# A change to a kernel

A Trainium2 kernel in raw Bass. Each change is traced through the code before it is run; then its result is given, and at the end why.

## The inputs

From the reference program:

~~~python
kernel_name = 'mk_vit_tower_d1_tok_img1024_r4_8304e5'
~~~

The reference program's inputs, by name, type and shape:

~~~text
x: float32 [32, 3, 128, 128]
L0_tok_W: float32 [768, 256]
L0_attn_W_qkv: float32 [256, 3072]
L0_attn_W_out: float32 [1024, 256]
L0_ffn_ln1_g: float32 [256]
L0_ffn_ln1_b: float32 [256]
L0_ffn_ln2_g: float32 [256]
L0_ffn_ln2_b: float32 [256]
L0_ffn_wq: float32 [256, 256]
L0_ffn_bq: float32 [256]
L0_ffn_wk: float32 [256, 256]
L0_ffn_bk: float32 [256]
L0_ffn_wv: float32 [256, 256]
L0_ffn_bv: float32 [256]
L0_ffn_wo: float32 [256, 256]
L0_ffn_bo: float32 [256]
L0_ffn_gate_w: float32 [256, 8]
L0_ffn_gate_b: float32 [8]
L0_ffn_w1: float32 [8, 256, 1024]
L0_ffn_b1: float32 [8, 1024]
L0_ffn_w2: float32 [8, 1024, 256]
L0_ffn_b2: float32 [8, 256]
~~~

## The kernel

This version passes the check below. Parts that the changes do not touch are left out, as marked.

~~~python
from contextlib import ExitStack
import concourse.bass as bass
from concourse import mybir
from concourse.alu_op_type import AluOpType as ALU
F32 = mybir.dt.float32
I32 = mybir.dt.int32
U32 = mybir.dt.uint32
ACT = mybir.ActivationFunctionType
AX_X = mybir.AxisListType.X
P = 128
IMAGES, CHANNELS, IMG, PATCH = 32, 3, 128, 16
GRID = IMG // PATCH
TOKENS = GRID * GRID
HID = 256
KH = HID // P
FEATURES = CHANNELS * PATCH * PATCH
FT = FEATURES // P
GROUP = 4
GROUPS = IMAGES // GROUP
GT = GROUP * TOKENS
FOLD = FEATURES // TOKENS
BANDS = GROUP * CHANNELS * GRID
FEATURE_LOADS = 16 * 2 * GROUP * CHANNELS
TILES = IMAGES * TOKENS // P
HEADS, D1, D2 = 16, 64, 16
PAIRS = HEADS // 2
HD = HEADS * D1
KO = HD // P
EXPERTS, FFN = 8, 1024
KF = FFN // P
# ... lines 31 to 33 left out
NOBODY = 2 * IMAGES * TOKENS
COLUMNS = {"ln1_g": 0, "ln1_b": 2, "ln2_g": 4, "ln2_b": 6, "bq": 8, "bk": 10, "bv": 12, "b1": 14}
ROWS = 14 + EXPERTS * KF
class Part:
    PHASES = {"start": "n", "first": "cn", "body": "cfn", "final": "cf", "last": "f"}
    def __init__(self, kind, i=None):
        self.kind = kind
        self.i = i
        phases = self.PHASES[kind]
        at = {"start": -1, "first": 0, "body": None if i is None else i + 1, "final": GROUPS - 1, "last": GROUPS}[kind]
        self.c = at if "c" in phases else None
        self.f = at - 1 if "f" in phases else None
        self.n = at + 1 if "n" in phases else None
class Ring:
    def __init__(self, nc, ctx, name, uses):
# ... lines 49 to 51 left out
        self.uses = {kind: [u for u in uses if u[1] in phases] for kind, phases in Part.PHASES.items()}
# ... lines 53 to 58 left out
    def _before(self, part, b, which):
        start, first, body, final = (self._count(kind, b)[which] for kind in ("start", "first", "body", "final"))
        return {
# ... lines 62 to 65 left out
            "last": start + first + (GROUPS - 2) * body + final,
# ... lines 67 to 70 left out
    def bank(self, part, step):
        return self.banks[self._where(part.kind, step) % 2]
# ... lines 73 to 76 left out
    def wait_full(self, engine, part, step):
        engine.wait_ge(self.full[self._where(part.kind, step) % 2], self._at(part, step, 0, 1))
    def wait_read(self, engine, part, step):
        engine.wait_ge(self.emptied[self._where(part.kind, step) % 2], self._at(part, step, 1, 1))
    def wait_read_in_previous(self, engine, part, step):
        tails = set()
        for kind in {"body": ("first", "body"), "final": ("body",), "last": ("final",)}[part.kind]:
            n = self._where(kind, step)
            tails.add((n % 2, self._count(kind, n % 2)[1] - self._count(kind, n % 2, n + 1)[1]))
# ... lines 86 to 89 left out
    def emptied_of(self, part, step):
        return self.emptied[self._where(part.kind, step) % 2]
def vit_tower(nc, x, tok_w, qkv_w, out_w, ln1_g, ln1_b, ln2_g, ln2_b, wq, bq, wk, bk, wv, bv, wo, bo,
              gate_w, gate_b, w1, b1, w2, b2, out):
    ctx = ExitStack()
    with ctx:
        def sb(name, shape, dt=F32, where=ctx):
            return where.enter_context(nc.sbuf_tensor(name, shape, dt))
        def sem(name):
            return ctx.enter_context(nc.semaphore(name))
        slot_rows = nc.dram_tensor("slot_rows", [SLOT_TILES * P, KEPT], F32, kind="Internal").ap()
        kept_all = sb("kept_all", [P, TILES, KEPT])
        logits_all = sb("logits_all", [P, TILES, EXPERTS])
        bo_row = sb("bo_row", [P, HID])
        gate_b_row = sb("gate_b_row", [P, EXPERTS])
        columns = sb("columns", [P, ROWS])
# ... lines 106 to 112 stand in the diff
        wait_carrier_pool = sb("wait_carrier_pool", [P, 4])
        iota_expert = sb("iota_expert", [P, EXPERTS])
        iota_tile = sb("iota_tile", [P, SLOT_TILES])
        iota_128 = sb("iota_128", [P, TILES])
        slot_of = sb("slot_of", [P, TILES], U32)
        expert_of = sb("expert_of", [P, SLOT_TILES], I32)
        def column(name, k, rows=slice(0, P)):
            return columns[rows, COLUMNS[name] + k:COLUMNS[name] + k + 1]
        tower = ExitStack()
        images_here = ExitStack()
        image_rows = sb("image_rows", [BANDS, PATCH, IMG], where=images_here)
        patch_rows = sb("patch_rows", [BANDS, GRID, PATCH, PATCH], where=images_here)
        images_here.close()
# ... lines 126 to 132 stand in the diff
        v_w = sb("v_w", [P, KH, HD], where=tower)
        out_w_sb = sb("out_w_sb", [P, KO, HID], where=tower)
# ... lines 135 to 154 stand in the diff
        u_bo = sb("u_bo", [P, 2, HID], where=tower)
        z1 = sb("z1", [P, 2, HID], where=tower)
# ... lines 157 to 163 stand in the diff
        vectors_here = ExitStack()
        vector_rows = sb("vector_rows", [ROWS, P], where=vectors_here)
        vectors_here.close()
        foT = sb("foT", [P, 2, KH, P], where=tower)
        x2 = sb("x2", [P, 2, HID], where=tower)
        small = {}
        for n in ("a", "u", "1", "2"):
            small[n] = (sb(f"stats_{n}", [P, 2, 6], where=tower), sb(f"moments_{n}", [P, 2, 2], where=tower),
                        sb(f"var_eps_{n}", [P, 2], where=tower), sb(f"rstd_{n}", [P, 2], where=tower))
        soft = {}
        for n in ("c", "f"):
            soft[n] = tuple(sb(f"{what}_{n}", [P, GROUP, PAIRS], where=tower) for what in ("max", "sum", "rsum"))
        tower.close()
        experts = ExitStack()
        expert_w = sb("expert_w", [P, EXPERTS, KH * FFN + KF * HID], where=experts)
# ... lines 179 to 202 left out
        turn = Ring(nc, ctx, "turn", [
# ... lines 204 to 206 left out
        proj = Ring(nc, ctx, "proj", [
            ("qk0", "c", 1), ("qk1", "c", 1), ("qk2", "c", 1), ("qk3", "c", 1), ("fqk0", "f", 1), ("fqk1", "f", 1),
            ("fv0", "f", 1), ("fv1", "f", 1), ("qk4", "c", 1), ("qk5", "c", 1), ("qk6", "c", 1), ("qk7", "c", 1), ("v00", "c", 1),
            ("v01", "c", 1), ("v10", "c", 1), ("v11", "c", 1), ("wo0", "f", 1), ("wo1", "f", 1), ("out0", "c", 1),
            ("gate0", "f", 1), ("gate1", "f", 1), ("tok0", "n", 1), ("tok1", "n", 1), ("out1", "c", 1)])
        score = Ring(nc, ctx, "score", [("fs0", "f", 1), ("fs1", "f", 1), ("fs2", "f", 1), ("fs3", "f", 1),
# ... lines 213 to 215 left out
        consts_made = sem("consts_made")
# ... lines 217 to 222 left out
        qkv_sorted = sem("qkv_sorted")
# ... lines 224 to 227 left out
        blocks_zero = sem("blocks_zero")
# ... lines 229 to 237 left out
        fq_heads_ready = sem("fq_heads_ready")
        softmax = {n: {s: sem(f"softmax_{n}_{s}") for s in ("max", "exp", "sum", "rsum", "probs")}
                   for n in ("c", "f")}
        residual_kept = sem("residual_kept")
# ... lines 242 to 264 left out
        expert_w1 = expert_w[:, :, 0:KH * FFN].rearrange("p e (k f) -> p e k f", k=KH)
        expert_w2 = expert_w[:, :, KH * FFN:].rearrange("p e (c h) -> p e c h", c=KF)
        by_token = features[:, 1:1 + GROUP * FEATURES].rearrange("p (n a) -> p n a", a=FOLD)
        def patches_of(n, half):
            at = n * PATCH * PATCH + 1 - half
            return (features[half * TOKENS:(half + 1) * TOKENS, at:at + PATCH * PATCH],
# ... lines 271 to 276 stand in the diff
            return per_group(FEATURE_LOADS, group, FEATURE_LOADS - FEATURE_LOADS // GROUP)
        block = ctx.enter_context(nc.Block())
        @block.sync
        def _(sync):
            def load_images(g):
                src = x[bass.ds(g * GROUP, GROUP)].rearrange("b c (i r) w -> (b c i) r w", i=GRID)
                sync.dma_start(image_rows[:], src).then_inc(image_landed, 16)
            def load_features(g, channels):
                sync.wait_ge(patch_rows_ready, g + 1)
                for n in channels:
                    for half in range(2):
                        sync.dma_start(*patches_of(n, half)).then_inc(features_landed, 16)
# ... lines 289 to 292 left out
            load_features(0, range((GROUP - 1) * CHANNELS))
            sync.dma_start(out_w_sb[:], out_w.rearrange("(c p) h -> p c h", p=P)).then_inc(out_w_landed, 16)
            def next_group(g):
                sync.wait_ge(image_used, g)
                load_images(g)
                load_features(g, range(GROUP * CHANNELS))
            next_group(1)
            sync.wait_ge(empty_row_made, 2)
            sync.dma_start(slot_rows.rearrange("(s p) h -> p s h", p=P),
                           empty_row[:].unsqueeze(1).broadcast_to([P, SLOT_TILES, KEPT])).then_inc(slots_cleared, 16)
            with sync.Fori(2, GROUPS) as g:
                next_group(g)
            def load_expert(e):
                sync.dma_start(expert_w1[:, e], w1[e].rearrange("(k p) f -> p k f", p=P))\
                    .then_inc(expert_landed[e], 16)
# ... lines 308 to 315 stand in the diff
            def load_slot_tile(s, buffer):
                sync.dma_start(slot_in[:, buffer], slot_rows[bass.ds(s * P, P), :]).then_inc(slot_in_landed[buffer], 16)
            def next_slot_tile(s, buffer):
                sync.wait_ge(slot_inT_full, s + 1)
                sync.wait_ge(slot_based, s + 1)
# ... lines 321 to 325 left out
            load_expert(EXPERTS - 1)
            with sync.Fori(0, (SLOT_TILES - 3) // 2) as pair:
                next_slot_tile(2 * pair, 0)
                next_slot_tile(2 * pair + 1, 1)
            next_slot_tile(SLOT_TILES - 3, 0)
        @block.gpsimd
# ... lines 332 to 338 stand in the diff
            pool.iota(iota_expert[:], pattern=[[1, EXPERTS]], base=0, channel_multiplier=0,
                      allow_small_or_imprecise_dtypes=True)
            pool.iota(iota_tile[:], pattern=[[1, SLOT_TILES]], base=0, channel_multiplier=0,
                      allow_small_or_imprecise_dtypes=True)
            pool.iota(iota_128[:], pattern=[[P, TILES]], base=0, channel_multiplier=0,
                      allow_small_or_imprecise_dtypes=True).then_inc(consts_made, 1)
            pool.wait_ge(consts_made, 1)
            pool.affine_select(out=identity[:], in_=identity[:], compare_op=ALU.not_equal, fill=1.0, base=0,
# ... lines 347 to 357 stand in the diff
            pool.memset(empty_row[:, 2 * HID:], float(NOBODY)).then_inc(empty_row_made, 1)
            pool.memset(fprobsT[:], 0.0)
            pool.memset(fv_heads[:], 0.0).then_inc(fv_heads_zero, 1)
            pool.wait_ge(patch_rows_ready, 1)
            for n in range((GROUP - 1) * CHANNELS, GROUP * CHANNELS):
                for half in range(2):
                    pool.dma_start(*patches_of(n, half)).then_inc(last_image_landed, 16)
            pool.wait_ge(qkv_landed, 32)
# ... lines 366 to 372 stand in the diff
                pool.wait_ge(norm[n]["moments"], per_group(2, group, 2))
                pool.tensor_tensor(var_eps[:], moments[:, :, 1], eps[:], ALU.add).then_inc(norm[n]["var_eps"], 1)
                pool.wait_ge(norm[n]["var_eps"], per_group(1, group, 1))
                pool.tensor_tensor(rstd[:], var_eps[:], minus_half[:], ALU.pow).then_inc(norm[n]["rstd"], 1)
            def scale_probs(n, tile, b, group):
                pool.wait_ge(softmax[n]["rsum"], per_group(GROUP, group, b + 1))
                rows = of_image(tile, b)
                pool.tensor_tensor(rows, rows, soft[n][2][:, b].unsqueeze(2).broadcast_to([P, PAIRS, TOKENS]),
                                   ALU.mult).then_inc(softmax[n]["probs"], 1)
            def bo_to_u(part):
                pool.wait_ge(norm["u"]["out"], per_group(2, part.f, 2))
                for j in range(2):
                    pool.tensor_tensor(u_bo[:, j], u[:, j], bo_row[:], ALU.add).then_inc(u_bo_ready, 1)
            def queries_by_head(part, images):
# ... lines 387 to 400 stand in the diff
                    pool.tensor_tensor(kept_all[:, bass.ds(part.f * 2 + j, 1), HID:2 * HID], h2[:, j:j + 1], x2[:, j:j + 1],
                                       ALU.add)\
                        .then_inc(residual_kept, 1)
            def keep_normed(part):
                for j in range(2):
                    pool.wait_ge(norm["2"]["out"], per_group(2, part.f, j + 1))
                    pool.tensor_copy(kept_all[:, bass.ds(part.f * 2 + j, 1), 0:HID], z2[:, j:j + 1]).then_inc(normed_kept, 1)
            def work(part):
# ... lines 409 to 419 left out
                if c is not None:
                    for b in range(GROUP):
# ... lines 422 to 428 left out
            work(Part("start"))
            for name, src in (("ln1_g", ln1_g), ("ln1_b", ln1_b), ("ln2_g", ln2_g), ("ln2_b", ln2_b),
                              ("bq", bq), ("bk", bk), ("bv", bv)):
                pool.dma_start(vector_rows[COLUMNS[name]:COLUMNS[name] + KH],
                               src.rearrange("(k p) -> k p", p=P)).then_inc(vectors_landed, 16)
# ... lines 434 to 437 left out
            for tile, src in ((wq_sb, wq), (wk_sb, wk), (wv_sb, wv), (wo_sb, wo), (gate_w_sb, gate_w)):
                pool.dma_start(tile[:], src.rearrange("(k p) h -> p k h", p=P)).then_inc(small_w_landed, 16)
            pool.wait_ge(rows_landed, 32)
            work(Part("first"))
            pool.wait_ge(slots_cleared, 16)
            with pool.Fori(0, GROUPS - 2) as i:
                work(Part("body", i))
            work(Part("final"))
            work(Part("last"))
# ... lines 447 to 457 left out
            def base(s, buffer, pair):
                e = pool.value_load(expert_of[0:1, bass.ds(s, 1)], min_val=0, max_val=EXPERTS - 1)
                pool.wait_ge(slot_in_landed[buffer], (pair + 1) * 16)
                pool.tensor_tensor(slot_base[:, buffer], slot_in[:, buffer, HID:2 * HID], b2_rows[:, bass.ds(e * HID, HID)],
                                   ALU.add)
                pool.tensor_copy(slot_token[:, buffer:buffer + 1], slot_in[:, buffer, 2 * HID:]).then_inc(slot_based, 1)
            def store(s, buffer):
                pool.wait_ge(slot_based, s + 1)
                pool.wait_ge(slot_out_ready, s + 1)
                pool.tensor_tensor(wait_carrier_pool[:, buffer:buffer + 1], eps[:, 0:1], eps[:, 0:1], ALU.add)
                pool.indirect_dma_start(out=out_rows,
                                        out_offset=bass.IndirectOffsetOnAxis(ap=slot_token[:, buffer:buffer + 1], axis=0),
                                        in_=slot_out[:], in_offset=None, bounds_check=IMAGES * TOKENS - 1,
                                        oob_is_err=False).then_inc(slot_out_stored, 16)
            pool.wait_ge(b2_landed, 16)
            base(0, 0, 0)
            pool.wait_ge(expert_landed[EXPERTS - 1], 32)
            pool.sem_inc(experts_resident, 1)
            base(1, 1, 0)
            store(0, 0)
            def slot_tile(s, buffer, pair):
                pool.wait_ge(slot_out_stored, 16 * s)
                pool.tensor_tensor(wait_carrier_pool[:, 2 + buffer:3 + buffer], eps[:, 0:1], eps[:, 0:1], ALU.add)
                base(s + 1, 1 - buffer, pair + 1)
# ... lines 482 to 489 left out
        def _(dve):
# ... lines 491 to 497 left out
            def normed(n, dst, src, group):
                dve.wait_ge(norm[n]["rstd"], per_group(1, group, 1))
                for j in range(2):
                    dve.tensor_scalar(dst[:, j], src[:, j], small[n][1][:, j, 0:1], small[n][3][:, j:j + 1],
                                      ALU.subtract, ALU.mult).then_inc(norm[n]["out"], 1)
            def minus_max(n, tile, b, part, step, group):
                score.wait_full(dve, part, step)
                scores = score.bank(part, step)[:].rearrange("p (h t) -> p h t", h=PAIRS)
                dve.tensor_reduce(soft[n][0][:, b], scores, AX_X, ALU.max).then_inc(softmax[n]["max"], 1)
                dve.wait_ge(softmax[n]["max"], per_group(GROUP, group, b + 1))
                dve.tensor_tensor(of_image(tile, b), scores,
                                  soft[n][0][:, b].unsqueeze(2).broadcast_to([P, PAIRS, TOKENS]), ALU.subtract)\
                    .then_inc(score.emptied_of(part, step), 1)
            def row_sums(n, tile, b, group):
                dve.wait_ge(softmax[n]["exp"], per_group(GROUP, group, b + 1))
                dve.tensor_reduce(soft[n][1][:, b], of_image(tile, b), AX_X, ALU.add)\
                    .then_inc(softmax[n]["sum"], 1)
                dve.wait_ge(softmax[n]["sum"], per_group(GROUP, group, b + 1))
                dve.reciprocal(soft[n][2][:, b], soft[n][1][:, b]).then_inc(softmax[n]["rsum"], 1)
            def from_ring(ring, part, step, dst, src):
                ring.wait_full(dve, part, step)
                dve.tensor_copy(dst, src(ring.bank(part, step))).then_inc(ring.emptied_of(part, step), 1)
# ... lines 520 to 527 stand in the diff
                dve.tensor_copy(patch_rows[:], image_rows[:].rearrange("p r (j w) -> p j r w", j=GRID))\
                    .then_inc(patch_rows_ready, 1)
            def qk_out(part, m):
# ... lines 531 to 540 stand in the diff
                dve.tensor_tensor(h2[:, j], proj.bank(part, f"out{j}")[:, 0:HID], h2[:, j], ALU.add)\
                    .then_inc(proj.emptied_of(part, f"out{j}"), 1)
            def work(part):
                c, f, n = part.c, part.f, part.n
                if f is not None:
                    proj.wait_read_in_previous(dve, part, "out1")
# ... lines 547 to 562 left out
                if f is not None:
                    proj.wait_full(dve, part, "fqk1")
                    bank = proj.bank(part, "fqk1")
                    dve.tensor_scalar(fq[:, 1], bank[:, 0:GT], column("bq", 1), None, ALU.add)
                    dve.tensor_scalar(fkT[:, 1], bank[:, GT:2 * GT], column("bk", 1), None, ALU.add)\
                        .then_inc(proj.emptied_of(part, "fqk1"), 1)
# ... lines 569 to 580 left out
                if f is not None:
                    odd_image_blocks(part, ("fpT00", "fpT01"), fprobsT)
                    minus_max("f", fprobs, 2, part, "fs2", f)
                    minus_max("f", fprobs, 3, part, "fs3", f)
# ... lines 585 to 602 left out
                if f is not None:
                    mix.wait_full(dve, part, "fo1")
                    for k in range(KH):
                        ins = dve.tensor_scalar(foT[:, 1, k], mix.bank(part, "fo1")[:, k * P:(k + 1) * P], column("bv", k),
                                                None, ALU.add)
                    ins.then_inc(mix.emptied_of(part, "fo1"), 1)
# ... lines 609 to 611 left out
                if f is not None:
                    for j in range(2):
                        dve.wait_ge(u_bo_ready, per_group(2, f, j + 1))
                        proj.wait_full(dve, part, f"wo{j}")
                        dve.tensor_tensor(x2[:, j], proj.bank(part, f"wo{j}")[:, 0:HID], u_bo[:, j], ALU.add)\
                            .then_inc(proj.emptied_of(part, f"wo{j}"), 1)
# ... lines 618 to 629 left out
                if f is not None:
                    for j in range(2):
                        proj.wait_full(dve, part, f"gate{j}")
                        dve.tensor_tensor(logits_all[:, bass.ds(f * 2 + j, 1)],
                                          proj.bank(part, f"gate{j}")[:, 0:EXPERTS].unsqueeze(1),
                                          gate_b_row[:].unsqueeze(1), ALU.add)\
                            .then_inc(proj.emptied_of(part, f"gate{j}"), 1)
# ... lines 637 to 644 left out
                    normed("a", z, h1, n)
                if c is not None:
                    h2_out(part, 1)
            by_patch(0)
            dve.wait_ge(qkv_landed, 32)
            by_kind = qkv_raw[:].rearrange("p k (m c s) -> p k s m c", m=PAIRS, s=3)
# ... lines 651 to 660 stand in the diff
            dve.wait_ge(rows_landed, 32)
            dve.wait_ge(columns_ready, 1)
            with dve.Fori(0, GROUPS - 2) as i:
                work(Part("body", i))
            work(Part("final"))
            work(Part("last"))
# ... lines 667 to 671 left out
            last = Part("last")
            for j in range(2):
                proj.wait_read(dve, last, f"gate{j}")
            dve.wait_ge(normed_kept, TILES)
            by_tile = [P, TILES, EXPERTS]
            ranks_of = iota_expert[:].unsqueeze(1).broadcast_to(by_tile)
            then(dve.tensor_reduce(r_max[:], logits_all[:], AX_X, ALU.max))
            then(dve.tensor_tensor(r_cand[:], logits_all[:], r_max[:].unsqueeze(2).broadcast_to(by_tile), ALU.is_lt))
            then(dve.scalar_tensor_tensor(r_cand[:], r_cand[:], float(EXPERTS), ranks_of, ALU.mult, ALU.add))
            then(dve.tensor_reduce(r_first[:], r_cand[:], AX_X, ALU.min))
            dve.tensor_tensor(chosen[:].rearrange("p e t -> p t e"), r_first[:].unsqueeze(2).broadcast_to(by_tile),
                              ranks_of, ALU.is_equal).then_inc(chosen_ready, 1)
            dve.wait_ge(ranks_ready, 2)
            ranks = score.banks[0][:, 0:EXPERTS * TILES].rearrange("p (e t) -> p e t", e=EXPERTS)
            totals = score.banks[1][:, 0:EXPERTS * TILES]
            totals_3d = totals.rearrange("p (e t) -> p e t", e=EXPERTS)
            flat = lambda tile: tile[:].rearrange("p e t -> p (e t)")
            then(dve.tensor_tensor_scan(flat(r_incl), ones[:], totals, 0.0, ALU.mult, ALU.add))
            then(dve.tensor_tensor(r_excl[:], r_incl[:], totals_3d, ALU.subtract))
            then(dve.tensor_reduce(r_count[:], totals_3d, AX_X, ALU.add))
            by_expert = [P, EXPERTS, TILES]
            then(dve.tensor_tensor(r_work[:], r_count[:].unsqueeze(2).broadcast_to(by_expert),
                                   iota_128[:].unsqueeze(1).broadcast_to(by_expert), ALU.is_gt))
            then(dve.tensor_reduce(r_tiles[:], r_work[:], AX_X, ALU.add))
            then(dve.tensor_tensor_scan(r_end[:], ones[:, 0:EXPERTS], r_tiles[:], 0.0, ALU.mult, ALU.add))
            then(dve.tensor_tensor(r_shift[:], r_end[:], r_tiles[:], ALU.subtract))
            then(dve.scalar_tensor_tensor(r_shift[:], r_shift[:], float(P), r_excl[:, :, 0], ALU.mult, ALU.subtract))
            then(dve.tensor_tensor(r_work[:], ranks, r_excl[:], ALU.add))
            then(dve.tensor_tensor(r_work[:], r_work[:], r_shift[:].unsqueeze(2).broadcast_to(by_expert), ALU.add))
            then(dve.tensor_tensor(r_work[:], r_work[:], chosen[:], ALU.mult))
            then(dve.tensor_reduce(r_slot[:], r_work[:].rearrange("p e t -> p t e"), AX_X, ALU.add))
            dve.tensor_copy(slot_of[:], r_slot[:]).then_inc(slots_ready, 1)
            by_slot = [P, SLOT_TILES, EXPERTS - 1]
            then(dve.tensor_tensor(r_ended[:], iota_tile[:].unsqueeze(2).broadcast_to(by_slot),
                                   r_end[:, 0:EXPERTS - 1].unsqueeze(1).broadcast_to(by_slot), ALU.is_ge))
            then(dve.tensor_reduce(r_expert[:], r_ended[:], AX_X, ALU.add))
# ... lines 708 to 711 left out
            def rows_in(s):
                turn_bank = turn.banks[0]
                dve.wait_ge(slot_inT_full, s + 1)
                for k in range(KH):
                    ins = dve.tensor_scalar(slot_inT[:, k], turn_bank[:, k * P:(k + 1) * P], column("ln2_g", k),
                                            column("ln2_b", k), ALU.mult, ALU.add)
# ... lines 718 to 723 left out
            def midT_half(s):
                dve.wait_ge(midT_full[1], s + 1)
                dve.wait_ge(b1_ready, s + 1)
                for n in range(KF // 2):
                    c = KF // 2 + n
                    ins = dve.tensor_scalar(midT[:, c], score.banks[1][:, n * P:(n + 1) * P], b1_now[:, c:c + 1], 0.0,
                                            ALU.add, ALU.max)
                ins.then_inc(midT_ready[1], 1)
            def rows_out(s, buffer, first=False):
# ... lines 733 to 736 left out
                dve.tensor_tensor(slot_out[:], mix.banks[0][:, 0:HID], slot_base[:, buffer], ALU.add)\
# ... lines 738 to 759 left out
        def _(act):
            def from_ring(ring, part, step, dst, src):
                ring.wait_full(act, part, step)
                act.activation(dst, src(ring.bank(part, step)), ACT.Copy).then_inc(ring.emptied_of(part, step), 1)
            def exps(n, tile, b, part, step, scale):
                score.wait_read(act, part, step)
                act.activation(of_image(tile, b), of_image(tile, b), ACT.Exp, scale=scale).then_inc(softmax[n]["exp"], 1)
# ... lines 767 to 784 stand in the diff
                    for j in range(2):
                        from_ring(turn, part, f"zT{j}", zT[:, :, j * P:(j + 1) * P],
                                  lambda bank: bank[:, 0:HID].rearrange("p (k t) -> p k t", k=KH))
                    qk_out(part, 0)
                    qk_out(part, 2)
                if f is not None:
                    turn.wait_full(act, part, "hnT")
                    for k in range(KH):
                        ins = act.activation(hnT[:, k], turn.bank(part, "hnT")[:, k * GT:(k + 1) * GT], ACT.Identity,
                                             scale=column("ln1_g", k), bias=column("ln1_b", k))
                    ins.then_inc(turn.emptied_of(part, "hnT"), 1)
                    proj.wait_full(act, part, "fqk0")
                    bank = proj.bank(part, "fqk0")
                    act.activation(fq[:, 0], bank[:, 0:GT], ACT.Identity, bias=column("bq", 0))
                    act.activation(fkT[:, 0], bank[:, GT:2 * GT], ACT.Identity, bias=column("bk", 0))\
                        .then_inc(proj.emptied_of(part, "fqk0"), 1)
                    for j in range(2):
                        proj.wait_full(act, part, f"fv{j}")
                        by_pair = proj.bank(part, f"fv{j}")[:, 0:HID].rearrange("p (g s d) -> p g s d", s=2, d=D2)
                        pairs = fv_heads[:, j].rearrange("p (g s) (r d) -> p g s r d", s=2, d=D2)
                        for side in range(2):
                            ins = act.activation(pairs[:, :, side, side], by_pair[:, :, side], ACT.Copy)
                        ins.then_inc(proj.emptied_of(part, f"fv{j}"), 1)
                if c is not None:
                    qk_out(part, 4)
                if f is not None:
                    exps("f", fprobs, 0, part, "fs0", D2 ** -0.5)
                if c is not None:
                    qk_out(part, 6)
                if f is not None:
                    exps("f", fprobs, 1, part, "fs1", D2 ** -0.5)
                if c is not None:
                    from_ring(proj, part, "v00", v_sb[:, 0, 0:512], lambda bank: bank[:])
                if f is not None:
                    even_image_blocks(part, ("fpT00", "fpT01"), fprobsT)
                    exps("f", fprobs, 2, part, "fs2", D2 ** -0.5)
                    exps("f", fprobs, 3, part, "fs3", D2 ** -0.5)
                if c is not None:
                    exps("c", probs, 0, part, "s0", D1 ** -0.5)
                    exps("c", probs, 1, part, "s1", D1 ** -0.5)
                if f is not None:
# ... lines 826 to 829 left out
                    ins.then_inc(mix.emptied_of(part, "fo0"), 1)
# ... lines 831 to 834 left out
                if c is not None:
                    exps("c", probs, 2, part, "s2", D1 ** -0.5)
                    exps("c", probs, 3, part, "s3", D1 ** -0.5)
# ... lines 838 to 841 left out
                if f is not None:
                    turn.wait_full(act, part, "z2T")
                    for k in range(KH):
                        ins = act.activation(hn2T[:, k], turn.bank(part, "z2T")[:, k * GT:(k + 1) * GT], ACT.Identity,
                                             scale=column("ln2_g", k), bias=column("ln2_b", k))
                    ins.then_inc(turn.emptied_of(part, "z2T"), 1)
                if c is not None:
                    if f is not None:
                        act.wait_ge(residual_kept, per_group(2, f, 2))
                    act.activation(h2[:], h1[:], ACT.Copy).then_inc(h1_moved, 1)
                    from_ring(mix, part, "o10", oT[:, 1, 0:KO // 2], lambda bank: bank[:].rearrange("p (a t) -> p a t", t=P))
                if n is not None:
                    if c is not None:
                        act.wait_ge(h1_moved, per_group(1, c, 1))
                    from_ring(proj, part, "tok0", h1[:, 0], lambda bank: bank[:, 0:HID])
            act.wait_ge(qkv_landed, 32)
            by_kind = qkv_raw[:].rearrange("p k (m c s) -> p k s m c", m=PAIRS, s=3)
# ... lines 859 to 865 stand in the diff
            with act.Fori(0, GROUPS - 2) as i:
                work(Part("body", i))
            work(Part("final"))
            work(Part("last"))
            def mid_half(s):
                act.wait_ge(mid_full[0], s + 1)
                act.activation(mid[:, 0:512], proj.banks[0][:], ACT.Copy).then_inc(mid_ready[0], 1)
            def midT_half(s):
                act.wait_ge(midT_full[0], s + 1)
                act.wait_ge(b1_ready, s + 1)
                for c in range(KF // 2):
                    ins = act.activation(midT[:, c], score.banks[0][:, c * P:(c + 1) * P], ACT.Relu, bias=b1_now[:, c:c + 1])
# ... lines 878 to 881 left out
                mid_half(s + 1)
            midT_half(SLOT_TILES - 1)
        @block.tensor
        def _(pe):
            def group_of(out_ap, pairs):
# ... lines 887 to 892 stand in the diff
                pe.wait_ge(features_landed, features_of(part.n))
                for j in range(2):
                    proj.wait_empty(pe, part, f"tok{j}")
                    group_of(proj.bank(part, f"tok{j}")[:, 0:HID],
                             [(by_token[:, j * P:(j + 1) * P, 2 * t], tok_w_sb[:, t]) for t in range(FT)])\
                        .then_inc(proj.full_of(part, f"tok{j}"), 1)
            def turn_rows(part, step, rows, ready, count):
                turn.wait_empty(pe, part, step)
                for j in range(2):
                    pe.wait_ge(ready, per_group(2, count, j + 1))
                    for k in range(KH):
                        ins = pe.transpose(turn.bank(part, step)[:, k * GT + j * P:k * GT + (j + 1) * P],
                                           rows[:, j, k * P:(k + 1) * P], identity[:])
                ins.then_inc(turn.full_of(part, step), 1)
            def turn_z(part):
                for j in range(2):
                    pe.wait_ge(norm["a"]["out"], per_group(2, part.c, j + 1))
                    turn.wait_empty(pe, part, f"zT{j}")
                    for k in range(KH):
                        ins = pe.transpose(turn.bank(part, f"zT{j}")[:, k * P:(k + 1) * P], z[:, j, k * P:(k + 1) * P],
                                           identity[:])
                        if (j, k) == (0, 0):
                            ins.then_inc(image_used, 1)
                    ins.then_inc(turn.full_of(part, f"zT{j}"), 1)
            def qk(part, m):
                step = f"qk{m}"
                if m == 0:
                    for j in range(2):
                        turn.wait_read(pe, part, f"zT{j}")
                proj.wait_empty(pe, part, step)
                for s in range(2):
                    ins = group_of(proj.bank(part, step)[:, s * GT:(s + 1) * GT],
                                   [(qk_w[:, k, m, s], zT[:, k]) for k in range(KH)])
                ins.then_inc(proj.full_of(part, step), 1)
            def values(part, j):
                for half in range(2):
                    step = f"v{j}{half}"
                    proj.wait_empty(pe, part, step)
                    for k in range(KH):
                        ins = pe.matmul(proj.bank(part, step)[:], zT[:, k, j * P:(j + 1) * P],
                                        v_w[:, k, half * 512:(half + 1) * 512], start=(k == 0), stop=(k == KH - 1))
                    ins.then_inc(proj.full_of(part, step), 1)
            def scores(part, b):
                if b == 0:
                    proj.wait_read(pe, part, "qk6")
# ... lines 938 to 957 stand in the diff
                for g in range(2):
                    step = f"{'f' if n == 'f' else ''}pT{j}{g}"
                    turn.wait_empty(pe, part, step)
                    for q in range(4):
                        m = 4 * g + q
                        ins = pe.transpose(turn.bank(part, step)[:, q * P:(q + 1) * P],
                                           tile[:, j, m].rearrange("p b t -> p (b t)"), identity[:])
                    ins.then_inc(turn.full_of(part, step), 1)
            def mix_values(part, j):
                for g in range(2):
                    turn.wait_read(pe, part, f"pT{j}{g}")
                    proj.wait_read(pe, part, f"v{j}{g}")
                for g in range(2):
                    step = f"o{j}{g}"
                    mix.wait_empty(pe, part, step)
                    for n in range(8):
                        h = 8 * g + n
                        rows = slice(h % 2 * D1, (h % 2 + 1) * D1)
                        ins = pe.matmul(mix.bank(part, step)[rows, n // 2 * P:(n // 2 + 1) * P],
                                        v_sb[:, j, h * D1:(h + 1) * D1], probsT[:, h], start=True, stop=True)
                    ins.then_inc(mix.full_of(part, step), 1)
            def fmix_values(part, j):
                for g in range(2):
                    turn.wait_read(pe, part, f"fpT{j}{g}")
# ... lines 982 to 984 left out
                for h in range(HEADS):
                    k, at = divmod(h * D2, P)
                    at -= at % (2 * D2)
                    ins = pe.matmul(mix.bank(part, step)[at:at + 2 * D2, k * P:(k + 1) * P], fv_heads[:, j, h],
# ... lines 989 to 1001 left out
            def fqkv(part):
                turn.wait_read(pe, part, "hnT")
                for m in range(KH):
                    proj.wait_empty(pe, part, f"fqk{m}")
                    for s, weights in enumerate((wq_sb, wk_sb)):
                        ins = group_of(proj.bank(part, f"fqk{m}")[:, s * GT:(s + 1) * GT],
                                       [(weights[:, k, m * P:(m + 1) * P], hnT[:, k]) for k in range(KH)])
                    ins.then_inc(proj.full_of(part, f"fqk{m}"), 1)
                for j in range(2):
                    proj.wait_empty(pe, part, f"fv{j}")
                    group_of(proj.bank(part, f"fv{j}")[:, 0:HID],
                             [(hnT[:, k, j * P:(j + 1) * P], wv_sb[:, k]) for k in range(KH)])\
                        .then_inc(proj.full_of(part, f"fv{j}"), 1)
            def gate(part):
                turn.wait_read(pe, part, "z2T")
# ... lines 1017 to 1021 left out
            def work(part):
# ... lines 1023 to 1081 left out
                    turn_rows(part, "z2T", z2, norm["2"]["out"], f)
                if c is not None:
                    mix_values(part, 1)
                if f is not None:
                    gate(part)
                if n is not None:
# ... lines 1088 to 1094 stand in the diff
            first = Part("first")
            work(first)
            for g in range(2):
                turn.wait_read(pe, first, f"pT1{g}")
            pe.wait_ge(vectors_landed, 128)
            pe.transpose(turn.banks[0][:, 0:ROWS], vector_rows[:], identity[0:ROWS, 0:ROWS]).then_inc(columns_turned, 1)
            pe.wait_ge(columns_ready, 1)
            pe.wait_ge(small_w_landed, 80)
            with pe.Fori(0, GROUPS - 2) as i:
                work(Part("body", i))
            work(Part("final"))
            work(Part("last"))
            pe.wait_ge(chosen_ready, 1)
            flat = chosen[:].rearrange("p e t -> p (e t)")
            pe.matmul(score.banks[0][:, 0:EXPERTS * TILES], earlier[:], flat, start=True, stop=True).then_inc(ranks_ready, 1)
            pe.matmul(score.banks[1][:, 0:EXPERTS * TILES], ones[:], flat, start=True, stop=True).then_inc(ranks_ready, 1)
# ... lines 1111 to 1113 left out
            def turn_in(s, buffer, pair):
                pe.wait_ge(slot_in_landed[buffer], (pair + 1) * 16)
                for k in range(KH):
                    ins = pe.transpose(turn.banks[0][:, k * P:(k + 1) * P], slot_in[:, buffer, k * P:(k + 1) * P],
                                       identity[:])
                ins.then_inc(slot_inT_full, 1)
            def up(s, e):
                pe.wait_ge(experts_resident, e + 1)
                pe.wait_ge(slot_inT_ready, s + 1)
                for half in range(2):
                    group_of(proj.banks[half][:],
                             [(slot_inT[:, k], expert_w[:, bass.ds(e, 1), k * FFN + half * 512:k * FFN + (half + 1) * 512])
                              for k in range(KH)]).then_inc(mid_full[half], 1)
            def turn_mid(s):
                for half in range(2):
                    pe.wait_ge(mid_ready[half], s + 1)
                    for n in range(KF // 2):
                        at = (half * KF // 2 + n) * P
                        ins = pe.transpose(score.banks[half][:, n * P:(n + 1) * P], mid[:, at:at + P], identity[:])
                    ins.then_inc(midT_full[half], 1)
            def down(s, e):
                for half in range(2):
                    pe.wait_ge(midT_ready[half], s + 1)
# ... lines 1137 to 1159 left out
def kernel(**inputs):
# ... lines 1161 to 1169 left out
    args.append(nc.dram_tensor("tower_out", (IMAGES, TOKENS, HID), F32, kind="ExternalOutput").ap())
# ... lines 1171 to 1173 left out
~~~

## The check

Each version is built for the chip and then run in the instruction-level simulator with its race detector on. The run must end, and the outputs must be finite and agree with the reference within bounds. A version can fail by a data race, a semaphore race, a deadlock, NaN or inf, wrong values, a read of memory that it has not written, or a refusal by the build. The simulator fills memory that was never written with NaN and refuses most reads of bytes that still belong to an earlier tile.

## Change 1, to the kernel above

~~~diff
--- before.py
+++ after.py
@@ -106,7 +106,8 @@
         identity = sb("identity", [P, P])
         earlier = sb("earlier", [P, P])
         ones = sb("ones", [P, P])
-        head_mask = sb("head_mask", [P, HEADS // KH])
+        head_of = sb("head_of", [P, HEADS // KH])
+        head_mask = sb("head_mask", [P, HEADS // KH // 2])
         minus_half = sb("minus_half", [P, 2])
         eps = sb("eps", [P, 2])
         wait_carrier = sb("wait_carrier", [P, 1])
@@ -126,7 +127,6 @@
         oT = sb("oT", [P, 2, KO, P], where=tower)
         probs = sb("probs", [P, 2, PAIRS, 2, TOKENS], where=tower)
         features = sb("features", [P, GROUP * FEATURES + 2], where=tower)
-        kT = sb("kT", [P, PAIRS, GT], where=tower)
         v_sb = sb("v_sb", [P, 2, HD], where=tower)
         tok_w_sb = sb("tok_w_sb", [P, FT, HID], where=tower)
         qk_w = sb("qk_w", [P, KH, PAIRS, 2, P], where=tower)
@@ -135,20 +135,21 @@
         raw_here = ExitStack()
         qkv_raw = sb("qkv_raw", [P, KH, 3 * HD], where=raw_here)
         raw_here.close()
-        q_diag = sb("q_diag", [P, PAIRS, GROUP, P], where=tower)
+        qkT = sb("qkT", [P, PAIRS, 2, GT], where=tower)
         probsT = sb("probsT", [P, HEADS, P], where=tower)
         h1 = sb("h1", [P, 2, HID], where=tower)
         z = sb("z", [P, 2, HID], where=tower)
         zT = sb("zT", [P, KH, GT], where=tower)
+        wq_sb = sb("wq_sb", [P, KH, HID], where=tower)
+        wk_sb = sb("wk_sb", [P, KH, HID], where=tower)
+        wv_sb = sb("wv_sb", [P, KH, HID], where=tower)
+        fq = sb("fq", [P, KH, GT], where=tower)
         h2 = sb("h2", [P, 2, HID], where=tower)
         fprobs = sb("fprobs", [P, 2, PAIRS, 2, TOKENS], where=tower)
         empty_here = ExitStack()
         empty_row = sb("empty_row", [P, KEPT], where=empty_here)
         empty_here.close()
-        fq_heads = sb("fq_heads", [P, 2, KH, HEADS // KH, TOKENS], where=tower)
-        wq_sb = sb("wq_sb", [P, KH, HID], where=tower)
-        wk_sb = sb("wk_sb", [P, KH, HID], where=tower)
-        wv_sb = sb("wv_sb", [P, KH, HID], where=tower)
+        fq_heads = sb("fq_heads", [P, GROUP, KH, HEADS // KH // 2, TOKENS], where=tower)
         wo_sb = sb("wo_sb", [P, KH, HID], where=tower)
         gate_w_sb = sb("gate_w_sb", [P, KH, EXPERTS], where=tower)
         u = sb("u", [P, 2, HID], where=tower)
@@ -157,7 +158,6 @@
         z2 = z1
         hnT = sb("hnT", [P, KH, GT], where=tower)
         hn2T = hnT
-        fq = sb("fq", [P, KH, GT], where=tower)
         fkT = sb("fkT", [P, KH, GT], where=tower)
         fv_heads = sb("fv_heads", [P, 2, HEADS, 2 * D2], where=tower)
         fprobsT = sb("fprobsT", [P, HEADS, P], where=tower)
@@ -271,6 +271,9 @@
                     patch_rows[n * GRID:(n + 1) * GRID].rearrange("p j r w -> p j (r w)"))
         def of_image(tile, b):
             return tile[:, b // 2, :, b % 2]
+        def heads_of(tile, step):
+            order = "p (g s m) t -> p g m s t" if step.startswith("f") else "p (g m s) t -> p g m s t"
+            return tile[:].rearrange(order, g=2, m=4)
         def per_group(per, group, done):
             return group * per + done
         def features_of(group):
@@ -308,8 +311,10 @@
                 sync.dma_start(expert_w2[:, e], w2[e].rearrange("(c p) h -> p c h", p=P))\
                     .then_inc(expert_landed[e], 16)
             proj.wait_read(sync, Part("final"), "out1")
-            for e in range(EXPERTS - 1):
+            for e in range(EXPERTS - 2):
                 load_expert(e)
+            score.wait_full(sync, Part("last"), "fs3")
+            load_expert(EXPERTS - 2)
             for j in range(2):
                 proj.wait_read(sync, Part("last"), f"gate{j}")
             sync.wait_ge(normed_kept, TILES)
@@ -332,7 +337,7 @@
         def _(pool):
             pool.memset(identity[:], 0.0)
             pool.memset(earlier[:], 1.0)
-            pool.memset(head_mask[:], 1.0)
+            pool.memset(head_of[:], 1.0)
             pool.memset(minus_half[:], -0.5)
             pool.memset(eps[:], EPS)
             pool.memset(ones[:], 1.0)
@@ -347,11 +352,14 @@
                                pattern=[[-1, P]], channel_multiplier=1)
             pool.affine_select(out=earlier[:], in_=earlier[:], compare_op=ALU.is_gt, fill=0.0, base=0,
                                pattern=[[1, P]], channel_multiplier=-1)
-            pool.affine_select(out=head_mask[:], in_=head_mask[:], compare_op=ALU.is_ge, fill=0.0, base=0,
+            pool.affine_select(out=head_of[:], in_=head_of[:], compare_op=ALU.is_ge, fill=0.0, base=0,
                                pattern=[[-D2, HEADS // KH]], channel_multiplier=1).then_inc(consts_made, 1)
             pool.wait_ge(consts_made, 2)
-            pool.affine_select(out=head_mask[:], in_=head_mask[:], compare_op=ALU.is_ge, fill=0.0, base=D2 - 1,
+            pool.affine_select(out=head_of[:], in_=head_of[:], compare_op=ALU.is_ge, fill=0.0, base=D2 - 1,
                                pattern=[[D2, HEADS // KH]], channel_multiplier=-1).then_inc(consts_made, 1)
+            pool.wait_ge(consts_made, 3)
+            pool.tensor_tensor(head_mask[:], head_of[:, 0:HEADS // KH // 2], head_of[:, HEADS // KH // 2:], ALU.add)\
+                .then_inc(consts_made, 1)
             pool.iota(kept_all[:, :, 2 * HID], pattern=[[P, TILES]], base=0, channel_multiplier=1,
                       allow_small_or_imprecise_dtypes=True)
             pool.memset(empty_row[:, 0:2 * HID], 0.0).then_inc(empty_row_made, 1)
@@ -366,7 +374,6 @@
             by_kind = qkv_raw[:].rearrange("p k (m c s) -> p k s m c", m=PAIRS, s=3)
             pool.tensor_copy(v_w[:, 1].rearrange("p (m c) -> p m c", m=PAIRS), by_kind[:, 1, 2]).then_inc(qkv_sorted, 1)
             pool.wait_ge(qkv_sorted, 3)
-            pool.memset(q_diag[:, PAIRS // 2:], 0.0)
             pool.memset(probsT[:], 0.0).then_inc(blocks_zero, 1)
             def root(n, group):
                 _, moments, var_eps, rstd = small[n]
@@ -387,14 +394,12 @@
                 for m in range(KH):
                     proj.wait_read(pool, part, f"fqk{m}")
                 for b in images:
-                    if b >= 2:
-                        score.wait_full(pool, part, f"fs{b - 2}")
                     for m in range(KH):
-                        pool.tensor_tensor(
-                            fq_heads[:, b % 2, m],
-                            fq[:, m, b * TOKENS:(b + 1) * TOKENS].unsqueeze(1).broadcast_to([P, HEADS // KH, TOKENS]),
-                            head_mask[:].unsqueeze(2).broadcast_to([P, HEADS // KH, TOKENS]),
-                            ALU.mult).then_inc(fq_heads_ready, 1)
+                        by_head = [P, HEADS // KH // 2, TOKENS]
+                        pool.tensor_tensor(fq_heads[:, b, m],
+                                           fq[:, m, b * TOKENS:(b + 1) * TOKENS].unsqueeze(1).broadcast_to(by_head),
+                                           head_mask[:].unsqueeze(2).broadcast_to(by_head),
+                                           ALU.mult).then_inc(fq_heads_ready, 1)
             def keep_residual(part):
                 for j in range(2):
                     proj.wait_read(pool, part, f"wo{j}")
@@ -520,8 +525,8 @@
             def odd_image_blocks(part, steps, dst):
                 for g, step in enumerate(steps):
                     turn.wait_full(dve, part, step)
-                    src = turn.bank(part, step)[TOKENS:P].rearrange("p (h t) -> p h t", h=8)
-                    dve.tensor_copy(dst[TOKENS:P, 8 * g:8 * g + 8, TOKENS:P], src)\
+                    dve.tensor_copy(heads_of(dst, step)[TOKENS:P, g, :, :, TOKENS:P],
+                                    turn.bank(part, step)[TOKENS:P].rearrange("p (m s t) -> p m s t", m=4, s=2))\
                         .then_inc(turn.emptied_of(part, step), 1)
             def by_patch(g):
                 dve.wait_ge(image_landed, 16 * (g + 1))
@@ -531,10 +536,7 @@
                 step = f"qk{m}"
                 proj.wait_full(dve, part, step)
                 bank = proj.bank(part, step)
-                for half in range(2):
-                    rows = slice(half * D1, (half + 1) * D1)
-                    dve.tensor_copy(q_diag[rows, m, :, rows], bank[rows, 0:GT].rearrange("p (b t) -> p b t", b=GROUP))
-                dve.tensor_copy(kT[:, m], bank[:, GT:2 * GT]).then_inc(proj.emptied_of(part, step), 1)
+                dve.tensor_copy(qkT[:, m].rearrange("p s t -> p (s t)"), bank[:]).then_inc(proj.emptied_of(part, step), 1)
             def h2_out(part, j):
                 proj.wait_full(dve, part, f"out{j}")
                 dve.wait_ge(h1_moved, per_group(1, part.c, 1))
@@ -651,10 +653,8 @@
             for s in range(2):
                 dve.tensor_copy(qk_w[:, 0, :, s], by_kind[:, 0, s])
             dve.tensor_copy(v_w[:, 0].rearrange("p (m c) -> p m c", m=PAIRS), by_kind[:, 0, 2]).then_inc(qkv_sorted, 1)
-            dve.wait_ge(qkv_sorted, 3)
-            dve.memset(q_diag[:, 0:PAIRS // 2], 0.0).then_inc(blocks_zero, 1)
             work(Part("start"))
-            dve.wait_ge(blocks_zero, 2)
+            dve.wait_ge(blocks_zero, 1)
             work(Part("first"))
             dve.wait_ge(columns_turned, 1)
             dve.tensor_copy(columns[:], turn.banks[0][:, 0:ROWS]).then_inc(columns_ready, 1)
@@ -767,18 +767,15 @@
             def even_image_blocks(part, steps, dst):
                 for g, step in enumerate(steps):
                     turn.wait_full(act, part, step)
-                    src = turn.bank(part, step)[0:TOKENS].rearrange("p (h t) -> p h t", h=8)
-                    act.activation(dst[0:TOKENS, 8 * g:8 * g + 8, 0:TOKENS], src, ACT.Copy)\
+                    act.activation(heads_of(dst, step)[0:TOKENS, g, :, :, 0:TOKENS],
+                                   turn.bank(part, step)[0:TOKENS].rearrange("p (m s t) -> p m s t", m=4, s=2), ACT.Copy)\
                         .then_inc(turn.emptied_of(part, step), 1)
             def qk_out(part, m):
                 step = f"qk{m}"
                 proj.wait_full(act, part, step)
                 bank = proj.bank(part, step)
-                for half in range(2):
-                    rows = slice(half * D1, (half + 1) * D1)
-                    act.activation(q_diag[rows, m, :, rows],
-                                   bank[rows, 0:GT].rearrange("p (b t) -> p b t", b=GROUP), ACT.Copy)
-                act.activation(kT[:, m], bank[:, GT:2 * GT], ACT.Copy).then_inc(proj.emptied_of(part, step), 1)
+                act.activation(qkT[:, m].rearrange("p s t -> p (s t)"), bank[:], ACT.Copy)\
+                    .then_inc(proj.emptied_of(part, step), 1)
             def work(part):
                 c, f, n = part.c, part.f, part.n
                 if c is not None:
@@ -859,7 +856,7 @@
             act.activation(qk_w[:, 1, :, 0], by_kind[:, 1, 0], ACT.Copy)
             act.activation(qk_w[:, 1, :, 1], by_kind[:, 1, 1], ACT.Copy).then_inc(qkv_sorted, 1)
             work(Part("start"))
-            act.wait_ge(blocks_zero, 2)
+            act.wait_ge(blocks_zero, 1)
             work(Part("first"))
             act.wait_ge(columns_ready, 1)
             act.wait_ge(fv_heads_zero, 1)
@@ -887,6 +884,8 @@
                 for n, (lhsT, rhs) in enumerate(pairs):
                     ins = pe.matmul(out_ap, lhsT, rhs, start=(n == 0), stop=(n == len(pairs) - 1))
                 return ins
+            def carry_wait(bank):
+                pe.matmul(bank[0:32, 0:2], identity[:, 0:32], identity[:, 0:2], start=True, stop=True)
             def tokens(part):
                 if part.kind == "start":
                     pe.wait_ge(last_image_landed, FEATURE_LOADS // GROUP)
@@ -938,20 +937,24 @@
                     proj.wait_read(pe, part, "qk7")
                 step = f"s{b}"
                 score.wait_empty(pe, part, step)
+                carry_wait(score.bank(part, step))
                 for m in range(PAIRS):
-                    ins = pe.matmul(score.bank(part, step)[:, m * TOKENS:(m + 1) * TOKENS], q_diag[:, m, b],
-                                    kT[:, m, b * TOKENS:(b + 1) * TOKENS], start=True, stop=True)
+                    for rows in (slice(0, D1), slice(D1, 2 * D1)):
+                        ins = pe.matmul(score.bank(part, step)[rows, m * TOKENS:(m + 1) * TOKENS],
+                                        qkT[rows, m, 0, b * TOKENS:(b + 1) * TOKENS],
+                                        qkT[rows, m, 1, b * TOKENS:(b + 1) * TOKENS], start=True, stop=True)
                 ins.then_inc(score.full_of(part, step), 1)
             def fscores(part, b):
                 pe.wait_ge(fq_heads_ready, per_group(GROUP * KH, part.f, KH * (b + 1)))
                 step = f"fs{b}"
                 score.wait_empty(pe, part, step)
+                carry_wait(score.bank(part, step))
                 for m in range(KH):
-                    for g in range(PAIRS // KH):
-                        at = (m * PAIRS // KH + g) * TOKENS
-                        ins = pe.matmul(score.bank(part, step)[:, at:at + TOKENS],
-                                        fq_heads[:, b % 2, m, 2 * g:2 * g + 2].rearrange("p h t -> p (h t)"),
-                                        fkT[:, m, b * TOKENS:(b + 1) * TOKENS], start=True, stop=True)
+                    for r in range(PAIRS // KH):
+                        at = (m * PAIRS // KH + r) * TOKENS
+                        for rows in (slice(0, P // 2), slice(P // 2, P)):
+                            ins = pe.matmul(score.bank(part, step)[rows, at:at + TOKENS], fq_heads[rows, b, m, r],
+                                            fkT[rows, m, b * TOKENS:(b + 1) * TOKENS], start=True, stop=True)
                 ins.then_inc(score.full_of(part, step), 1)
             def turn_probs(part, n, tile, j, group):
                 pe.wait_ge(softmax[n]["probs"], per_group(GROUP, group, 2 * j + 2))
@@ -1088,7 +1091,7 @@
                     tokens(part)
                 if c is not None:
                     out_proj(part, 1)
-            pe.wait_ge(consts_made, 3)
+            pe.wait_ge(consts_made, 4)
             pe.wait_ge(tok_w_landed, 16)
             work(Part("start"))
             pe.wait_ge(qkv_sorted, 3)
~~~

### Trace

1. The hunks, in order.
 - Constants: `head_of` [P,8] is new; `head_mask` shrinks to [P,4].
 - Tower: `kT` (8 KiB) goes and `q_diag` becomes `qkT` [P,8,2,256]. `wq_sb`, `wk_sb`, `wv_sb` and `fq` move ahead of `h2`. `fq_heads` becomes [P,4,2,4,64].
 - `heads_of` is new.
 - Sync: experts 0-5 load after `out1`, expert 6 after `fs3` is full.
 - Pool: the mask is built on `head_of`, with a fourth `consts_made` increment. The `q_diag` memset goes, and so does the `fs{b-2}` wait.
 - DVE and ACT: block copies use `heads_of`; `qk_out` is one copy. The DVE memset and its `qkv_sorted` wait go, and the `blocks_zero` waits become 1.
 - PE: `carry_wait` is added, the score matmuls are K=64 on row halves, and the `consts_made` wait is 4.

2. Layout from the tower base, KiB per partition. oT 0-8, probs 8-16, features 16-28 plus 8 bytes (what follows starts a few bytes later than given), v_sb 28-36, tok_w_sb 36-42, qk_w 42-58, v_w 58-66, out_w_sb 66-74, qkT 74-90, probsT 90-98, h1 98-100, z 100-102, zT 102-104, wq 104-106, wk 106-108, wv 108-110, fq 110-112, h2 112-114, fprobs 114-122, fq_heads 122-130, then wo_sb. The tower is 8 KiB smaller, so space is no concern.

3. Does `qkv_raw` overlay a buffer used too soon? Its size is 2·3072·4 = 24 KiB, 74-98, exactly qkT plus probsT. The first writers of qkT are `qk_out` on ACT and DVE in `work(first)`. Both wait for `blocks_zero` 1, whose only printed increment is now Pool's `probsT` memset, after `pool.wait_ge(qkv_sorted, 3)`. The three increments of `qkv_sorted` come after the raw reads of Pool, DVE and ACT. `work(start)` now runs on DVE without the removed wait; it touches h1 and z from 98 on, outside raw. The overlay is closed by that Pool wait.

4. Does lowering `blocks_zero` lose an order for `fprobsT`? Its memset is issued earlier on Pool than the increment, and that queue is FIFO with each core keeping its own partitions. DVE waits for the later increment. No printed wait for 2 remains.

5. `empty_row` lies at the head of fq_heads, 122 KiB on. fq_heads is first written when an f phase exists, that is in `body`. Pool waits for `slots_cleared` 16 before it, so the DMA that reads `empty_row` has finished.

6. `expert_w` is 16 KiB per expert. Experts 0-5 cover 0-96: oT up to part of probsT, all c or n buffers. At final `out1` read, PE has finished scores, `mix_values` and `out_proj`, so they are dead. Expert 6 covers 96-112: probsT tail, h1, z, zT, wq, wk, wv, fq. The last f phase still uses the last four. Does `fs3` full cover them? `fscores` for b=3 waits for `fq_heads_ready` 8 in its group, so Pool's eight reads of fq are complete. Those followed both fqk evacuations, so the writes of fq are complete too. `fqkv` issues the fqk and fv matmuls in one function, and fs3 cannot be issued ahead of its fqk producers without a deadlock. The Trainium skill's TensorE page says matmuls complete in program order, so wv is read out as well. h1 was copied to h2 before `h2_out`, hence before `out1`. Expert 7 covers 112-128 and still waits for the gates and `normed_kept`. The PE worklist itself is left out, but this dependence fixes the order.

7. The tensors behind `expert_w`, and the loads at lines 321-325, are left out. They alias late f buffers that moved by 6 or 8 KiB. Nothing printed shows a conflict or rules one out; this remains a residual risk.

8. Mask. Iota brings `consts_made` to 1, the first `head_of` select to 2, the second to 3, and the add to 4, each behind a wait for the preceding count. `head_of[p,h]` is 1 where p//16 = h. The sum gives `head_mask[p,r]` = 1 where (p//16)%4 = r. Could the later Pool read of it be unordered? PE waits for 4 before any work, and queries follow fqk reads, which follow PE.

9. Removed fs wait. Image b now has its own slot, for b = 0..3. Could Pool overwrite slot b of group f while PE reads group f-1? `queries_by_head` waits for this group's `fqk0` and `fqk1` reads. Their full signals come from PE after the old group's fscores. Closed for the first body trip (no old readers), a middle trip and the last. Increments remain 2 per image, matching `KH * (b + 1)`: 2, 4, 6, 8.

10. `qk_out`. The proj bank has 512 floats: q in 0:256, k in 256:512, both written by PE. `qkT[:, m]` flattened is 512. The first `scores` waits for reads of qk6 and qk7, one per proj bank; earlier same-bank reads are counted in those. Overwriting qkT in the next group needs a qk full signal, issued after the old scores. Clean.

11. c scores, m=0, b=0: rows 0:64 give head 0 at partitions 0:64, columns 0:64; rows 64:128 give head 1 at partitions 64:128. At m=7 the columns are 448:512. The full [128,512] bank is written, as `minus_max` reads it. The old zero-padded product gives the same sums.

12. f scores, m=1, r=3: columns (4+3)·64 = 448. The lower half masks to head 8+3 = 11, the upper to head 8+4+3 = 15. Are the probabilities then filed under the right head? Transposing pair 4g+q gives columns (q, s, t), and `heads_of` with "(g s m)" targets head 8g+4s+m, so g=1, m=3 gives 11 and 15. For c steps "(g m s)" gives 8g+2m+s. Step names `fpT..` start with f and `pT..` do not. Destination and source are both [64,4,2,64], three free dims; start partitions are 0 on ACT and 64 on DVE. The zero blocks stay untouched.

13. `carry_wait`: K=128, M=32, N=2, fp32, into a score bank that `wait_empty` has cleared for PE. `identity` is ready by `consts_made` 4. The scribble on [0:32,0:2] is overwritten by the first head's matmul, start=True. Does a later start clear a live sum? Every matmul is its own group, and only bits are cleared, not data.

14. Do two row tiles collide in one bank? The skill's PSUM page measures that error for different row tiles in one bank and quadrant. Here the lower row tile writes quadrants 0-1, the upper 2-3. The vendor guide it quotes is stricter, forbidding different row tiles in one bank at once, so this is the place with the least margin. `carry_wait` writes quadrant 0 only and spans all row groups, so it also stands ahead of both halves. Operand and output starts 0 and 64 match legal tile positions. The final matmul carries the increment, and completion is in program order, so the readers are covered.

15. Sync's new `score.wait_full` waits for a PE-only cumulative count; PE's last part needs nothing sync loads afterwards, so no cycle forms.

16. Weighing: no printed fault stands. The riskiest new access is expert 6 landing on wq, wk, wv and fq, closed by `score.wait_full(sync, Part("last"), "fs3")`. After it come the row tiles sharing a bank, separated by quadrant, and the unseen aliases of step 7. The forecast is a pass.

Verdict before the run: it passes the check (chance of passing: 84 in 100).

### Result

The version passed the check.

## Why change 1 passed

A near version failed with a data race:

~~~text
RaceCondition: Single-core race (core 0)
READ(h2) without proper synchronization with prior op WRITE(expert_w) that updates expert_landed6 to 32, but this READ only waited on expert_landed6 >= 0. The prior op is SDMA packets on HWDGE queue of SP (qSPDynamicHW) engines 0,1,2,3,4,5,6,7,8,9,10,11,12,13,14,15 (#212 on engine 0).
Prior Instruction I-162 :  SP DMACopy out=[dt.float32@expert_w_set+26624:[[32768, 128], [256, 8], [1, 256]]] in=[dt.float32@in_L0_ffn_w2_set+1572864:[[256, 128], [32768, 8], [1, 256]]] queue=qSPDynamicHW mode=Copy oob_is_err=True cce_op=AluOpType.bypass single_packet=False ant_dge_precooked=True  update:S[expert_landed6]+=16
[cut]
~~~

From that version to this one:

~~~diff
--- before.py
+++ after.py
@@ -144,4 +144,5 @@
         wk_sb = sb("wk_sb", [P, KH, HID], where=tower)
         wv_sb = sb("wv_sb", [P, KH, HID], where=tower)
+        fq = sb("fq", [P, KH, GT], where=tower)
         h2 = sb("h2", [P, 2, HID], where=tower)
         fprobs = sb("fprobs", [P, 2, PAIRS, 2, TOKENS], where=tower)
@@ -158,5 +159,4 @@
         hnT = sb("hnT", [P, KH, GT], where=tower)
         hn2T = hnT
-        fq = sb("fq", [P, KH, GT], where=tower)
         fkT = sb("fkT", [P, KH, GT], where=tower)
         fv_heads = sb("fv_heads", [P, 2, HEADS, 2 * D2], where=tower)
@@ -314,5 +314,5 @@
             for e in range(EXPERTS - 2):
                 load_expert(e)
-            proj.wait_read(sync, Part("last"), "fv1")
+            score.wait_full(sync, Part("last"), "fs3")
             load_expert(EXPERTS - 2)
             for j in range(2):
~~~

The easiest place to break is the early load of expert 6 over tower buffers that the last f phase still uses. Each expert takes 16 KiB per partition, so expert 6 covers 96 to 112 KiB from the tower base. In the passing version `fq` stands at 110 to 112 KiB and `h2` starts at 112 KiB (plus a few bytes because of `features`), outside expert 6.

The near version declared `fq` after `hnT`, so `h2` stood at 110 to 112 KiB. Its message names a READ of `h2` against the write at `expert_w_set+26624`. That is 6·4096 + 2048, the w2 half of expert 6, at 104 to 112 KiB. The reader is likely Pool's `h2[:, j:j + 1]` plus `x2` add, which follows the `wo` reads. `proj.wait_read(sync, Part("last"), "fv1")` does not cover that add, and neither would `fs3`, so the move of `fq` removes this race.

`fq` in that place needs a later wait. `score.wait_full(sync, Part("last"), "fs3")` supplies it: `fs3` follows `fq_heads_ready` at 8 in its group, so Pool's eight reads of `fq` are done. The `fv1` wait with the new layout was not run. The rule comes from the code and the message: a load over aliased bytes that a compute engine reads must be ordered after the last such read.

The trace in hindsight. The forecast was right. Step 6 decided it, on the layout of step 2: expert 6 ends at 112 KiB, `h2` starts there, and `fs3` covers `fq` and `wv_sb`. Step 6 did not say that `h2` stays safe by its place rather than by the `fs3` wait; step 16 credits only the wait. Step 7 rested on left-out lines, and the pass settles its aliases for the simulator. Step 6 also inferred part of PE's order from printed dependences, its `work` being left out. The row tiles of step 14 passed in the simulator. On the chip they are not run, and the quoted vendor guide stays stricter than the measured bank and quadrant case.

To carry over. When a load into overlaid memory is moved earlier, lay out the bytes it covers and check the last reader of each buffer there against its wait; declaration order decides the case as much as the wait does.
